# A change to a kernel

A Trainium2 kernel in raw Bass. Each change is traced through the code before it is run; then its result is given, and at the end why.

## The inputs

From the reference program:

~~~python
kernel_name = 'mk_cond_resid_d2_seqx_r8_3fe478'
~~~

The reference program's inputs, by name, type and shape:

~~~text
x: float32 [8, 128, 128]
itok_B_0_8: int32 [8]
itok_B_0_2: int32 [8]
L0_cond_W1: float32 [10, 128, 32]
L0_cond_b1: float32 [10, 32]
L0_cond_W2: float32 [10, 32, 128]
L0_cond_b2: float32 [10, 128]
L0_cond_gamma: float32 [10, 128]
L0_cond_beta: float32 [10, 128]
L1_cond_expert_wi: float32 [4, 128, 512]
L1_cond_expert_wo: float32 [4, 512, 128]
L1_cond_share_wi: float32 [3, 128, 512]
L1_cond_share_wo: float32 [3, 512, 128]
L1_cond_gate_vecs: float32 [3, 4]
L1_cond_gate_w1: float32 [512, 128]
L1_cond_gate_w2: float32 [128, 4]
~~~

## The kernel

This version passes the check below. Parts that the changes do not touch are left out, as marked.

~~~python
from contextlib import ExitStack
import concourse.bass as bass
from concourse import mybir
def conditional_residual_mlps(
    nc: bass.Bass,
    x: bass.AP,
    language: bass.AP,
    kind: bass.AP,
    W1: bass.AP,
    b1: bass.AP,
    W2: bass.AP,
    b2: bass.AP,
    gamma: bass.AP,
    beta: bass.AP,
    expert_wi: bass.AP,
    expert_wo: bass.AP,
    share_wi: bass.AP,
    share_wo: bass.AP,
    gate_vecs: bass.AP,
    gate_w1: bass.AP,
    gate_w2: bass.AP,
    out: bass.AP,
):
# ... lines 24 to 26 left out
    ALU = mybir.AluOpType
    ACT = mybir.ActivationFunctionType
    AX = mybir.AxisListType
    B, S, D = x.shape
    L, _, A = W1.shape
    E, _, F = expert_wi.shape
    SH = share_wi.shape[0]
    T = gate_vecs.shape[0]
    G = SH + 1
    P = 128
    HB = P // A
    NH = B // HB
    HT = HB * S
    FC = F // P
    M = SH + E
    EPS = 1e-5
    assert S == P and D == P and HT == 512 and E == T + 1 and NH == 2 and FC == 4
    ALL, PARTS = None, (0, 1)
    SIZES = (2, 3, 4)
    SLOT_OF = [(par, i) for par in range(2) for i in range(len(SIZES))]
    SLOTS = len(SLOT_OF)
    RUNS = ([("shared", 0, m, ALL) for m in range(SH - 1)]
# ... lines 49 to 51 left out
    SETS, RING = SH + SLOTS, 4
    BUFS = SH + RING
    NQ, NK = 2 * len(SIZES), B + 1
    STEPS = {0: {3: 3, 4: 3, 5: -3, 6: 3}, 1: {0: 1, 2: 1, 3: -2, 4: 4, 5: 1, 6: -2, 7: 1}, 2: {0: 4, 4: -4},
             3: {1: -2, 3: 2, 5: -2, 6: 2, 8: -2}, 4: {3: -2, 4: 2, 6: -2}, 5: {4: -2}}
    UNITS = [(r, c) for r in range(len(RUNS)) for c in range(FC)]
    FIRST_SLOT, END_SLOT = SH - 1, SH - 1 + SLOTS
    LAST = len(RUNS) - 1
    GATE_RUN = LAST - SH
    WARM = 8
    NBUF = 3
    AHEAD = NBUF - 1
    PAIR = 2
    PAIRS = B // PAIR
    GATES = [END_SLOT * FC + 6, (GATE_RUN + 1) * FC + 1]
    BY_POOL = (0, 1)
    MIXTURE_AT = [[(4 + i, i % G, 2 + i // G) for i in range(2 * G)],
                  [(4, 0, HB), (5, 0, HB + 1), (6, 1, HB), (7, 1, HB + 1), (9, 2, HB), (10, 2, HB + 1)]]
    E_AT = {(FIRST_SLOT + 3) * FC + 2 + b: [b] for b in range(B)}
    O_AT = {END_SLOT * FC + 2: [0, 1], END_SLOT * FC + 3: [2, 3], END_SLOT * FC + 4: [4]}
    O_AT.update({END_SLOT * FC + b: [b] for b in range(HB + 1, B)})
    SET_ORDER = [0, 1] + list(range(SH, SETS)) + [2]
    HIGH_AT = {2: [(3, 0)], 3: [(3, 1)], 6: [(4, 0)], 7: [(4, 1)], 9: [(5, 0)], 10: [(5, 1)]}
    for n, w in enumerate(SET_ORDER[5:]):
        HIGH_AT.update({(n + 3) * FC: [(w, 0)], (n + 3) * FC + 2: [(w, 1)]})
    RESULTS = {10: 0, 12: 1}
    ctx = ExitStack()
    with ctx:
        def sb(name, shape, dt=f32):
            return ctx.enter_context(nc.sbuf_tensor(name, shape, dt))
        def sem(name):
            return ctx.enter_context(nc.semaphore(name))
        x_in = sb("x_in", [P, B, D])
        lang_p = sb("lang_p", [P, B], i32)
        kind_p = sb("kind_p", [P, B], i32)
        W1s = sb("W1s", [P, B, A])
        W2z = sb("W2z", [P, NH, HB, D])
        b1_l = sb("b1_l", [L, A])
        par_l = sb("par_l", [L, 3, D])
        gv = sb("gv", [P, T, E])
        gw1 = sb("gw1", [P, G, D])
        gw2 = sb("gw2", [P, G])
        w_raw = sb("w_raw", [P, 2, BUFS, F])
        ident = sb("ident", [P, P])
        ones = sb("ones", [P, P])
        lang_no = sb("lang_no", [L, 1])
        one = sb("one", [1, 2])
        lang_f = sb("lang_f", [L, B])
        onehot = sb("onehot", [L, B])
        b1_c = sb("b1_c", [P, NH])
        cols_c = sb("cols_c", [P, 2, B])
        warm = sb("warm", [P, HT], mybir.dt.bfloat16)
        xT = sb("xT", [P, B * S])
        ha = sb("ha", [P, NH, S])
        xT_beta = sb("xT_beta", [P, B * S])
        z = sb("z", [P, B, D])
        stats = sb("stats", [P, B, 6])
        mv = sb("mv", [P, B, 2])
        minus_half = sb("minus_half", [P, PAIR])
        ve = sb("ve", [P, B])
        rstd = sb("rstd", [P, B])
        x1T = sb("x1T", [P, B * S])
        x1hl = sb("x1hl", [P, B, 2, S], f32r)
        xs = sb("xs", [P, B, 2, S], f32r)
        wh = sb("wh", [P, 2, SETS, F], f32r)
        wl = sb("wl", [P, 2, SETS, F], f32r)
# ... lines 118 to 132 left out
        N_TAB = B + 2 * NQ
# ... lines 134 to 138 left out
        es = sb("es", [P, 2, B, S])
        gprod = sb("gprod", [P, NH, HB, G])
        gmax = sb("gmax", [P, NH, HB])
        ge = sb("ge", [P, NH, HB, G])
# ... lines 143 to 150 left out
        bank = [ctx.enter_context(nc.psum_tensor(f"bank{n}", [P, 512], f32)) for n in range(8)]
        h_ps = bank[0:NBUF]
        b1_ps = bank[1]
        cols_ps = bank[0]
        acc = bank[3:5]
        xt_ps = [bank[5], bank[3]]
        w1_ps = bank[6]
        y_ps = [bank[7], bank[4], bank[5], bank[7]]
        zt_ps = [bank[1:3], [bank[6], bank[5]]]
        gh_ps = bank[6]
        gl_ps = gh_ps[:, P:]
        last_acc = bank[7]
        t_ps = [bank[5], bank[5], bank[0], bank[1]]
        s_lang, s_kind, s_b1in, s_par, s_gv, s_gate = (
            sem(n) for n in ("s_lang", "s_kind", "s_b1in", "s_par", "s_gv", "s_gate"))
        s_x = [sem(f"s_x_half{h}") for h in range(NH)]
        s_w1 = [sem(f"s_w1_half{h}") for h in range(NH)]
        s_w2 = [sem(f"s_w2_half{h}") for h in range(NH)]
        s_wi = [sem(f"s_wi{w}") for w in range(SETS)]
        s_wo = [sem(f"s_wo{w}") for w in range(SETS)]
        s_ident = sem("s_ident")
        s_gb = sem("s_gb")
        s_ones = sem("s_ones")
        s_langno = sem("s_langno")
        s_zero = sem("s_zero")
        s_onehot = sem("s_onehot")
        s_warm = sem("s_warm")
        s_one = sem("s_one")
        s_cols = sem("s_cols")
        s_colsc = sem("s_colsc")
        s_b1c = sem("s_b1c")
        s_b1p = sem("s_b1p")
        s_xt = sem("s_xt")
        s_xtc = [sem(f"s_xtc_half{h}") for h in range(NH)]
        s_ve = sem("s_ve")
        s_h0 = sem("s_h0")
        s_h0a = sem("s_h0a")
        s_y = sem("s_y")
        s_xb = sem("s_xb")
        s_stat = sem("s_stat")
        s_mv = sem("s_mv")
        s_rstd = sem("s_rstd")
        s_z = sem("s_z")
        s_zt = sem("s_zt")
        s_x1 = sem("s_x1")
        s_x1h = sem("s_x1h")
        s_x1l = sem("s_x1l")
        s_wh = [sem(f"s_wh{w}") for w in range(SETS)]
        s_wl = [sem(f"s_wl{w}") for w in range(SETS)]
        s_mm1 = sem("s_mm1")
# ... lines 201 to 206 left out
        s_seqno = sem("s_seqno")
# ... lines 208 to 227 left out
        def half(h):
            return slice(h * HB, (h + 1) * HB)
        def cols(h):
            return slice(h * HT, (h + 1) * HT)
        def seq(b):
            return slice(b * S, (b + 1) * S)
        def pair(n):
            return slice(n * PAIR * S, (n + 1) * PAIR * S)
        def on_all(row):
            return row.rearrange("(a b) -> a b", a=1).to_broadcast([P, B])
        def set_of(r):
            return RUNS[r][2] if RUNS[r][0] == "shared" else r - FIRST_SLOT + SH
        def buf(w):
            return w if w < SH else SH + (w - SH) % RING
        def place(k, what):
            return B + SLOTS * what + k
        def size(k):
            return SIZES[SLOT_OF[k][1]]
        def tokens(row, part):
            if part is ALL:
                return row
            n = S // len(PARTS)
            return row.rearrange("p (s t) -> p s t", t=S)[:, :, part * n:(part + 1) * n]
        def packed(row, r):
            run = RUNS[r]
            if run[0] == "shared":
                return row if run[3] is ALL else row[:, 0:HT // len(PARTS)].rearrange("p (s t) -> p s t", s=HB)
            return row[:, 0:size(run[1]) * S].rearrange("p (s t) -> p s t", t=S)
        def acc_of(r):
            if RUNS[r][0] != "shared":
                return packed(acc[r % 2][:, :], r)
            _, h, m, part = RUNS[r]
            return tokens((last_acc if part is not ALL and m == SH - 1 else acc[r % 2])[:, :], part)
        results = list(RESULTS.values()) + list(range(len(RESULTS), PAIRS))
        block = ctx.enter_context(nc.Block())
        def loaded(engine, name, row, tops):
            regs = [engine.alloc_register(f"{name}{n}") for n in range(len(tops))]
            engine.reg_load(regs, row)
            return [engine.snap(reg, min_val=0, max_val=top) for reg, top in zip(regs, tops)]
        def load_starts(engine):
            engine.wait_ge(s_tab, 1)
            return loaded(engine, "start", tab_i[0:1, place(0, 0):place(SLOTS, 0)], [B - size(k) for k in range(SLOTS)])
        def load_adapters(engine, h, js):
            first, last = h * HB + js[0], h * HB + js[-1]
            langs = loaded(engine, f"lang{first}_", lang_p[0:1, first:last + 1], [L - 1] * len(js))
            for j, lang in zip(js, langs):
                engine.dma_start(W1s[:, h * HB + j, :],
                                 W1[bass.ds(lang, 1), :, :].rearrange("l d a -> (l d) a")).then_inc(s_w1[h], 16)
            engine.wait_ge(s_zero, 1)
            for j, lang in zip(js, langs):
                engine.dma_start(W2z[A * j:A * j + A, h, j, :],
                                 W2[bass.ds(lang, 1), :, :].rearrange("l a d -> (l a) d")).then_inc(s_w2[h], 16)
        def load_wi(engine, w, src):
            if w >= SH + RING:
                engine.wait_ge(s_wl[w - RING], 2)
            engine.dma_start(w_raw[:, 0, buf(w), :], src).then_inc(s_wi[w], 16)
        def load_wo(engine, w, src):
            engine.dma_start(w_raw[:, 1, buf(w), :].rearrange("p (c d) -> p c d", d=D),
                             src.rearrange("(c p) d -> p c d", p=P)).then_inc(s_wo[w], 16)
        @block.sync
        def _(sp):
            sp.dma_start(lang_p[:, :], on_all(language)).then_inc(s_lang, 16)
            sp.dma_start(x_in[:, half(0), :], x[half(0), :, :].rearrange("b s d -> s b d")).then_inc(s_x[0], 16)
            sp.dma_start(kind_p[:, :], on_all(kind)).then_inc(s_kind, 16)
            sp.dma_start(x_in[:, half(1), :], x[half(1), :, :].rearrange("b s d -> s b d")).then_inc(s_x[1], 16)
            def load_slot(k):
                e = experts[k]
                load_wi(sp, SH + k, expert_wi[bass.ds(e, 1), :, :].rearrange("e d f -> (e d) f"))
                load_wo(sp, SH + k, expert_wo[bass.ds(e, 1), :, :].rearrange("e f d -> (e f) d"))
# ... lines 297 to 306 left out
            def placed(b):
                return xs[:, :, :, :].bitcast(f32)[:, bass.ds(ranks[b], 1), :, :]
            def given(b):
                return x1hl[:, b:b + 1, :, :].bitcast(f32)
            sp.wait_ge(s_x1h, PAIRS // 2)
            sp.wait_ge(s_x1l, PAIRS // 2)
            for b in range(HB):
                sp.dma_start(placed(b), given(b)).then_inc(s_xs, 16)
# ... lines 315 to 319 left out
            for k in range(RING, SLOTS):
                load_slot(k)
            sp.wait_ge(s_x1h, PAIRS)
            sp.wait_ge(s_x1l, PAIRS)
            for b in range(HB, B):
                sp.dma_start(given(b), placed(b)).then_inc(s_back, 16)
            for i, n in enumerate(results):
                b = slice(n * PAIR, (n + 1) * PAIR)
                sp.wait_ge(s_o, i + 1)
                sp.dma_start(out[b, :, :].rearrange("b s d -> s b d"), o_sb[:, b, :]).then_inc(s_store, 16)
            sp.wait_ge(s_store, 16 * PAIRS)
        @block.gpsimd
        def _(pool):
            chain = [0]
            def link(ins):
                chain[0] += 1
                ins.then_inc(s_pool, 1)
                pool.wait_ge(s_pool, chain[0])
            nc.gpsimd.iota(lang_no[:, :], pattern=[[0, 1]], base=0, channel_multiplier=1,
                           allow_small_or_imprecise_dtypes=True).then_inc(s_langno, 1)
            nc.gpsimd.iota(seq_no[:, :], pattern=[[1, NK]], base=0, channel_multiplier=0,
                           allow_small_or_imprecise_dtypes=True).then_inc(s_seqno, 1)
            link(nc.gpsimd.memset(ident[:, :], 0.0))
            nc.gpsimd.affine_select(out=ident[:, :], in_=ident[:, :], compare_op=ALU.not_equal, fill=1.0,
                                    base=0, pattern=[[-1, P]], channel_multiplier=1).then_inc(s_ident, 1)
            pool.dma_start(par_l[:, 0, :], b2).then_inc(s_par, 16)
            pool.dma_start(par_l[:, 1, :], gamma).then_inc(s_gb, 16)
            pool.dma_start(par_l[:, 2, :], beta).then_inc(s_gb, 16)
            pool.dma_start(gv[:, :, :].rearrange("p t e -> p (t e)"),
                           gate_vecs.rearrange("(o t) e -> o (t e)", o=1).to_broadcast([P, T * E])).then_inc(s_gv, 16)
            link(nc.gpsimd.memset(minus_half[:, :], -0.5))
            link(nc.gpsimd.memset(steps[:, :, :, :], 0.0))
            for q, at in STEPS.items():
                for k, v in at.items():
                    nc.gpsimd.memset(steps[:, :, q, k:k + 1], float(v)).then_inc(s_steps, 1)
            for par in range(2):
                nc.gpsimd.memset(steps[:, par, len(SIZES):, 0:1], 2.0 + par).then_inc(s_steps, 1)
            def inverse_deviation(n):
                pool.wait_ge(s_ve, n + 1)
                b = slice(n * PAIR, (n + 1) * PAIR)
                nc.gpsimd.tensor_tensor(rstd[:, b], ve[:, b], minus_half[:, :], ALU.pow).then_inc(s_rstd, 1)
            def weights_low(w, ks=(0, 1)):
                for k in ks:
                    pool.wait_ge(s_wh[w], k + 1)
                    nc.gpsimd.tensor_tensor(wl[:, k, w, :], w_raw[:, k, buf(w), :],
                                            wh[:, k, w, :].bitcast(f32), ALU.subtract).then_inc(s_wl[w], 1)
            def sequence_weights():
                pool.wait_ge(s_tab, 1)
                pool.wait_ge(s_gvq, 2)
                link(nc.gpsimd.tensor_tensor(gq[:, :, :], gq[:, :, :], gm[:, :].unsqueeze(2).to_broadcast([P, T, E]),
                                             ALU.mult))
                for par, ts, e in ((0, slice(0, 1), 0), (0, slice(1, 3), 2), (1, slice(0, 2), 1), (1, slice(2, 3), 3)):
                    n = ts.stop - ts.start
                    link(nc.gpsimd.tensor_tensor(picked[:, par, ts, :], of_type[:, ts, :],
                                                 gq[:, ts, e:e + 1].to_broadcast([P, n, B]), ALU.mult))
                link(nc.gpsimd.tensor_tensor(w_seq[:, :, :], picked[:, :, 0, :], picked[:, :, 1, :], ALU.add))
                nc.gpsimd.tensor_tensor(w_seq[:, :, :], w_seq[:, :, :], picked[:, :, 2, :], ALU.add).then_inc(s_wseq, 1)
            inverse_deviation(0)
            inverse_deviation(1)
# ... lines 379 to 386 left out
            for w in SET_ORDER[4:]:
                weights_low(w)
            pool.wait_ge(s_g, 1)
            for b in BY_POOL:
                link(nc.gpsimd.tensor_tensor(prod[:, :, :], mix[:, :, seq(b)],
                                             g[:, 0, b, :].unsqueeze(2).to_broadcast([P, G, S]), ALU.mult))
                link(nc.gpsimd.tensor_tensor(prod2[:, :, :], prod[:, 0:2, :], prod[:, 2:4, :], ALU.add))
                link(nc.gpsimd.tensor_tensor(prod1[:, 0, :], prod2[:, 0, :], prod2[:, 1, :], ALU.add))
                nc.gpsimd.tensor_tensor(comb[:, b, :], prod1[:, 0, :], x1T[:, seq(b)], ALU.add).then_inc(s_part, 1)
            pool.wait_ge(s_g, 2)
            n, b, j = PAIRS - 1, slice(B - PAIR, B), slice(HB - PAIR, HB)
            pool.wait_ge(s_out, LAST - 1)
            link(nc.gpsimd.tensor_tensor(prod[:, :, :].rearrange("p (i b) s -> p i b s", i=2),
                                         mix[:, 0:2, pair(n)].rearrange("p i (b s) -> p i b s", s=S),
                                         g[:, 1, j, 0:2].rearrange("p b i -> p i b").unsqueeze(3)
                                         .to_broadcast([P, 2, PAIR, S]), ALU.mult))
            link(nc.gpsimd.tensor_tensor(prod2[:, :, :], prod[:, 0:2, :], prod[:, 2:4, :], ALU.add))
            link(nc.gpsimd.tensor_tensor(prod1[:, :, :], prod2[:, :, :],
                                         x1T[:, pair(n)].rearrange("p (b s) -> p b s", s=S), ALU.add))
            pool.wait_ge(s_out, LAST)
            link(nc.gpsimd.tensor_tensor(prod[:, 0:2, :], mix[:, 2, pair(n)].rearrange("p (b s) -> p b s", s=S),
                                         g[:, 1, j, 2:3].to_broadcast([P, PAIR, S]), ALU.mult))
            nc.gpsimd.tensor_tensor(comb[:, b, :], prod1[:, :, :], prod[:, 0:2, :], ALU.add).then_inc(s_part, 1)
        @block.scalar
        def _(act):
            act.wait_ge(s_one, 1)
            nc.scalar.activation(one[:, 1:2], one[:, 0:1], ACT.Exp)
            act.dma_start(b1_l[:, :], b1).then_inc(s_b1in, 16)
            act.wait_ge(s_lang, 16)
            load_adapters(act, 0, (2, 3))
            load_wi(act, 0, share_wi[0, :, :])
            load_wo(act, 0, share_wo[0, :, :])
            def add_beta(h, js=range(HB)):
                act.wait_ge(s_colsc, 1)
                if h == 0:
                    act.wait_ge(s_xtc[0], 1)
                for b in (h * HB + j for j in js):
                    nc.scalar.activation(xT_beta[:, seq(b)], xT[:, seq(b)], ACT.Identity,
                                         bias=cols_c[:, 1, b:b + 1]).then_inc(s_xb, 1)
            def adapter_relu(h):
                act.wait_ge(s_h0, h + 1)
                act.wait_ge(s_b1c, 1)
                nc.scalar.activation(ha[:, h, :], w1_ps[:, seq(h)], ACT.Relu, bias=b1_c[:, h:h + 1]).then_inc(s_h0a, 1)
            def x1_high(n):
                act.wait_ge(s_x1, n + 1)
                if n >= PAIRS // 2:
                    for b in range(n * PAIR, (n + 1) * PAIR):
                        ins = nc.scalar.activation(xs[:, bass.ds(ranks[b], 1), 0, :],
                                                   x1T[:, seq(b)].rearrange("p (a s) -> p a s", a=1), ACT.Copy)
                    ins.then_inc(s_x1h, 1)
                    return
                nc.scalar.activation(x1hl[:, n * PAIR:(n + 1) * PAIR, 0, :],
                                     x1T[:, pair(n)].rearrange("p (b s) -> p b s", s=S), ACT.Copy).then_inc(s_x1h, 1)
            def weights_high(w, k):
                act.wait_ge((s_wi, s_wo)[k][w], 16)
                nc.scalar.activation(wh[:, k, w, :], w_raw[:, k, buf(w), :], ACT.Copy).then_inc(s_wh[w], 1)
            def hidden_high(u):
                act.wait_ge(s_mm1, u + 1)
                if u >= NBUF:
                    act.wait_ge(s_mm2, u - NBUF + 1)
                r = UNITS[u][0]
                nc.scalar.activation(packed(hh[:, u % NBUF, :], r), packed(h_ps[u % NBUF][:, :], r),
                                     ACT.Relu).then_inc(s_hh, 1)
            def shared_output(r):
                _, h, m, part = RUNS[r]
                act.wait_ge(s_mm2, (r + 1) * FC)
                dst, src = tokens(mix[:, 1 + m, cols(h)], part), acc_of(r)
                if r == GATE_RUN:
                    dst, src = dst[:, :, 0], src[:, :, 0]
                nc.scalar.activation(dst, src, ACT.Copy).then_inc(s_out, 1)
            def slot_output(r):
                act.wait_ge(s_mm2, (r + 1) * FC)
                k = RUNS[r][1]
                if SLOT_OF[k][1]:
                    act.wait_ge(s_out, r)
                nc.scalar.activation(es[:, SLOT_OF[k][0], bass.ds(starts[k], size(k)), :], acc_of(r),
                                     ACT.Copy).then_inc(s_out, 1)
            def gate_exp(h):
                act.wait_ge(s_gd, h + 1)
                nc.scalar.activation(ge[:, h, :, :], ge[:, h, :, :], ACT.Exp).then_inc(s_ge, 1)
            def result(n):
                act.wait_ge(s_ot, results.index(n) + 1)
                nc.scalar.activation(o_sb[:, n * PAIR:(n + 1) * PAIR, :].rearrange("p b d -> p (b d)"),
                                     t_ps[n][:, 0:PAIR * S], ACT.Copy).then_inc(s_o, 1)
            def gate_vec_exp():
                act.wait_ge(s_gvq, 1)
                nc.scalar.activation(gq[:, :, :], gq[:, :, :], ACT.Exp).then_inc(s_gve, 1)
# ... lines 474 to 478 left out
            act.wait_ge(s_xt, 2)
            nc.scalar.activation(xT[:, cols(1)], xt_ps[1][:, :], ACT.Copy).then_inc(s_xtc[1], 1)
            weights_high(0, 0)
            add_beta(0)
# ... lines 483 to 488 left out
            for u, (r, c) in enumerate(UNITS):
# ... lines 490 to 498 left out
                if r and c == (2 if r <= FIRST_SLOT else 1):
                    if RUNS[r - 1][0] == "shared":
                        shared_output(r - 1)
                    else:
                        slot_output(r - 1)
                for h in range(NH):
                    if u == GATES[h] + 3:
                        gate_exp(h)
# ... lines 507 to 509 left out
        @block.vector
        def _(dve):
            chain = [0]
            def link(ins):
                chain[0] += 1
                ins.then_inc(s_dve, 1)
                dve.wait_ge(s_dve, chain[0])
            nc.vector.memset(warm[:, :], 0.0).then_inc(s_warm, 1)
            nc.vector.memset(one[:, 0:1], 1.0).then_inc(s_one, 1)
            nc.vector.memset(W2z[:, :, :, :], 0.0).then_inc(s_zero, 1)
            nc.vector.memset(ones[:, :], 1.0).then_inc(s_ones, 1)
            dve.wait_ge(s_lang, 16)
            link(nc.vector.tensor_copy(lang_f[:, :], lang_p[0:L, :]))
            dve.wait_ge(s_langno, 1)
            nc.vector.tensor_scalar(onehot[:, :], lang_f[:, :], lang_no[:, :], None, ALU.is_equal).then_inc(s_onehot, 1)
            def tt(dst, a, b, op):
                link(nc.vector.tensor_tensor(dst, a, b, op))
            def stt(dst, a, scalar, b, op0, op1):
                link(nc.vector.scalar_tensor_tensor(out=dst, in0=a, scalar=scalar, in1=b, op0=op0, op1=op1))
            def total(dst, src):
                link(nc.vector.tensor_reduce(dst, src, AX.X, ALU.add))
            def one_seq(row):
                return row.rearrange("p (a s) -> p a s", a=1)
            def across(v, n):
                return v.unsqueeze(1).to_broadcast([P, n, v.shape[1]])
            def down(v, n):
                return v.unsqueeze(2).to_broadcast([P, v.shape[1], n])
            def sort_by_type():
                dve.wait_ge(s_kind, 16)
                dve.wait_ge(s_seqno, 1)
                no_b = seq_no[:, 0:B]
                link(nc.vector.tensor_copy(kind_f[:, :], kind_p[:, :]))
                tt(below[:, :, :], across(kind_f[:, :], 2), down(seq_no[:, 1:3], B), ALU.is_lt)
                total(split[:, :], below[:, :, :])
                tt(of_type[:, :, :], across(kind_f[:, :], T), down(seq_no[:, 0:T], B), ALU.is_equal)
                tt(reached[:, :, :], down(split[:, :], NK), across(seq_no[:, :], 2), ALU.is_ge)
                stt(key[:, :], kind_f[:, :], float(B), no_b, ALU.mult, ALU.add)
                tt(sq[:, :, :], across(key[:, :], B), down(key[:, :], B), ALU.is_lt)
                total(tab[:, 0:B], sq[:, :, :])
            def window_tables():
                dve.wait_ge(s_steps, sum(len(at) for at in STEPS.values()) + 2)
                tt(taken[:, :, :, :], steps[:, :, :, :], reached[:, :, :].unsqueeze(2).to_broadcast([P, 2, NQ, NK]),
                   ALU.mult)
                total(tab[:, B:].rearrange("p (w s i) -> p s w i", w=2, s=2),
                      taken[:, :, :, :].rearrange("p s (w i) k -> p s w i k", w=2))
                nc.vector.tensor_copy(tab_i[:, :], tab[:, :]).then_inc(s_tab, 1)
            def gate_vec_shift():
                dve.wait_ge(s_gv, 16)
                link(nc.vector.tensor_scalar(gv[:, :, :], gv[:, :, :], 10.0, None, ALU.mult))
                link(nc.vector.tensor_reduce(gm[:, :], gv[:, :, :], AX.X, ALU.max))
                nc.vector.tensor_tensor(gq[:, :, :], gv[:, :, :], gm[:, :].unsqueeze(2).to_broadcast([P, T, E]),
                                        ALU.subtract).then_inc(s_gvq, 1)
            def gate_vec_sum():
                dve.wait_ge(s_gve, 1)
                link(nc.vector.tensor_reduce(gs[:, :], gq[:, :, :], AX.X, ALU.add))
                nc.vector.reciprocal(gm[:, :], gs[:, :]).then_inc(s_gvq, 1)
            def load_ranks(lo, hi):
                dve.wait_ge(s_tab, 1)
                return dict(zip(range(lo, hi), loaded(dve, f"rank{lo}_", tab_i[0:1, lo:hi], [B - 1] * (hi - lo))))
            def norm_stats(n):
                dve.wait_ge(s_y, n + 1)
                for b in range(n * PAIR, (n + 1) * PAIR):
                    nc.vector.bn_stats(stats[:, b, :], y_ps[n][:, seq(b % PAIR)]).then_inc(s_stat, 1)
                for b in range(n * PAIR, (n + 1) * PAIR):
                    dve.wait_ge(s_stat, b + 1)
                    nc.vector.bn_aggr(mv[:, b, :], stats[:, b, :]).then_inc(s_mv, 1)
                dve.wait_ge(s_mv, PAIR * (n + 1))
                b = slice(n * PAIR, (n + 1) * PAIR)
                nc.vector.tensor_scalar(ve[:, b], mv[:, b, 1], EPS, None, ALU.add).then_inc(s_ve, 1)
            def norm_apply(n):
                dve.wait_ge(s_rstd, n + 1)
                for b in range(n * PAIR, (n + 1) * PAIR):
                    dve.wait_ge(s_mv, b + 1)
                    nc.vector.tensor_scalar(z[:, b, :], y_ps[n][:, seq(b % PAIR)], mv[:, b, 0:1], rstd[:, b:b + 1],
                                            ALU.subtract, ALU.mult).then_inc(s_z, 1)
            def x1_transposed(n):
                h, k = divmod(n, 2)
                dve.wait_ge(s_zt, n + 1)
                dve.wait_ge(s_xb, PAIR * (n + 1))
                for i in range(PAIR):
                    b = n * PAIR + i
                    ins = nc.vector.scalar_tensor_tensor(out=x1T[:, seq(b)], in0=zt_ps[h][k][:, seq(i)],
                                                         scalar=cols_c[:, 0, b:b + 1], in1=xT_beta[:, seq(b)],
                                                         op0=ALU.mult, op1=ALU.add)
                ins.then_inc(s_x1, 1)
            def x1_low(n):
                dve.wait_ge(s_x1h, n + 1)
                if n >= PAIRS // 2:
                    for b in range(n * PAIR, (n + 1) * PAIR):
                        place_b = bass.ds(ranks[b], 1)
                        ins = nc.vector.tensor_tensor(xs[:, place_b, 1, :], one_seq(x1T[:, seq(b)]),
                                                      xs[:, place_b, 0, :].bitcast(f32), ALU.subtract)
                    ins.then_inc(s_x1l, 1)
                    return
                b = slice(n * PAIR, (n + 1) * PAIR)
                nc.vector.tensor_tensor(x1hl[:, b, 1, :], x1T[:, pair(n)].rearrange("p (b s) -> p b s", s=S),
                                        x1hl[:, b, 0, :].bitcast(f32), ALU.subtract).then_inc(s_x1l, 1)
            def weights_low(m, k):
                dve.wait_ge(s_wh[m], k + 1)
                nc.vector.tensor_tensor(wl[:, k, m, :], w_raw[:, k, m, :], wh[:, k, m, :].bitcast(f32),
                                        ALU.subtract).then_inc(s_wl[m], 1)
            def hidden_low(u):
                dve.wait_ge(s_hh, u + 1)
                r = UNITS[u][0]
                nc.vector.scalar_tensor_tensor(out=packed(hl[:, u % NBUF, :], r),
                                               in0=packed(h_ps[u % NBUF][:, :], r), scalar=0.0,
                                               in1=packed(hh[:, u % NBUF, :].bitcast(f32), r), op0=ALU.max,
                                               op1=ALU.subtract).then_inc(s_hl, 1)
            def even_part(b):
                dve.wait_ge(s_out, FIRST_SLOT + len(SIZES))
                dve.wait_ge(s_wseq, 1)
                nc.vector.tensor_scalar(one_seq(mix[:, 0, seq(b)]), es[:, 0, bass.ds(ranks[b], 1), :],
                                        w_seq[:, 0, b:b + 1], None, ALU.mult).then_inc(s_ec_even, 1)
            def odd_part(b):
                dve.wait_ge(s_out, END_SLOT)
                dve.wait_ge(s_ec_even, b + 1)
                nc.vector.scalar_tensor_tensor(out=one_seq(mix[:, 0, seq(b)]), in0=es[:, 1, bass.ds(ranks[b], 1), :],
                                               scalar=w_seq[:, 1, b:b + 1], in1=one_seq(mix[:, 0, seq(b)]),
                                               op0=ALU.mult, op1=ALU.add).then_inc(s_ec, 1)
            def gate_products(h):
                dve.wait_ge(s_ga, h + 1)
                nc.vector.scalar_tensor_tensor(out=gprod[:, h, :, :],
                                               in0=gh_ps[:, 0:HB].unsqueeze(2).to_broadcast([P, HB, G]), scalar=0.0,
                                               in1=gw2[:, :].unsqueeze(1).to_broadcast([P, HB, G]), op0=ALU.max,
                                               op1=ALU.mult).then_inc(s_gp, 1)
            def gate_shift(h):
                dve.wait_ge(s_gl, h + 1)
                logits = gl_ps[:, 0:HB * G].rearrange("p (b g) -> p b g", g=G)
                link(nc.vector.tensor_reduce(gmax[:, h, :], logits, AX.X, ALU.max))
                nc.vector.tensor_tensor(ge[:, h, :, :], logits, gmax[:, h, :].unsqueeze(2).to_broadcast([P, HB, G]),
                                        ALU.subtract).then_inc(s_gd, 1)
            def gate_weights(h):
                dve.wait_ge(s_ge, h + 1)
                link(nc.vector.tensor_reduce(gsum[:, h, :], ge[:, h, :, :], AX.X, ALU.add))
                link(nc.vector.reciprocal(grec[:, h, :], gsum[:, h, :]))
                nc.vector.tensor_tensor(g[:, h, :, :], ge[:, h, :, :], grec[:, h, :].unsqueeze(2).to_broadcast([P, HB, G]),
                                        ALU.mult).then_inc(s_g, 1)
                dve.wait_ge(s_g, h + 1)
            done = {}
            def mixture_term(i, b):
                if b in done:
                    dve.wait_ge(s_dve, done[b])
                if i == 0:
                    dve.wait_ge(s_ec, b + 1)
                h, j = divmod(b, HB)
                ins = nc.vector.scalar_tensor_tensor(
                    out=comb[:, b, :], in0=mix[:, i, seq(b)] if h == 0 or i < G - 1 else last_acc[:, seq(j)],
                    scalar=g[:, h, j, i:i + 1], in1=comb[:, b, :] if i else x1T[:, seq(b)],
                    op0=ALU.mult, op1=ALU.add)
                if i == G - 1:
                    ins.then_inc(s_comb, 1)
                else:
                    chain[0] += 1
                    ins.then_inc(s_dve, 1)
                    done[b] = chain[0]
            dve.wait_ge(s_xt, 1)
            nc.vector.tensor_copy(xT[:, cols(0)], xt_ps[0][:, :]).then_inc(s_xtc[0], 1)
            dve.wait_ge(s_b1p, 1)
            nc.vector.tensor_copy(b1_c[:, :], b1_ps[:, 0:NH]).then_inc(s_b1c, 1)
            sort_by_type()
            window_tables()
            norm_stats(0)
            norm_stats(1)
            dve.wait_ge(s_cols, 1)
            nc.vector.tensor_copy(cols_c[:, :, :].rearrange("p n b -> p (n b)"), cols_ps[:, 0:2 * B]).then_inc(s_colsc, 1)
            norm_apply(0)
            norm_apply(1)
            dve.wait_ge(s_colsc, 1)
            x1_transposed(0)
            x1_transposed(1)
            x1_low(0)
# ... lines 681 to 683 left out
            for u, (r, c) in enumerate(UNITS):
# ... lines 685 to 704 left out
                for b in O_AT.get(u, ()):
                    odd_part(b)
                for h in range(NH):
                    if u == GATES[h] + 2:
                        gate_products(h)
# ... lines 710 to 718 left out
            for b in range(HB, B):
                if b == B - PAIR:
                    dve.wait_ge(s_part, len(BY_POOL) + 1)
                mixture_term(G - 1, b)
            dve.wait_ge(s_ot, PAIRS)
            dve.wait_ge(s_o, PAIRS - 1)
            nc.vector.tensor_copy(o_sb[:, B - PAIR:B, :].rearrange("p b d -> p (b d)"),
                                  t_ps[PAIRS - 1][:, 0:PAIR * S]).then_inc(s_o, 1)
        @block.tensor
        def _(pe):
            def transpose_x(h):
                pe.wait_ge(s_x[h], 16)
                for j in range(HB):
                    mm = nc.tensor.transpose(xt_ps[h][:, seq(j)], x_in[:, h * HB + j, :], ident[:, :])
                mm.then_inc(s_xt, 1)
            def adapter_in(h):
                pe.wait_ge(s_xtc[h], 1)
                pe.wait_ge(s_w1[h], 16 * HB)
                if h:
                    pe.wait_ge(s_h0a, h)
                for j in range(HB):
                    mm = nc.tensor.matmul(w1_ps[A * j:A * j + A, seq(h)], W1s[:, h * HB + j, :], xT[:, seq(h * HB + j)],
                                          start=True, stop=True, skip_group_check=True)
                mm.then_inc(s_h0, 1)
            def adapter_bias():
                for j in range(HB):
                    mm = nc.tensor.matmul(b1_ps[A * j:A * j + A, 0:NH], b1_l[:, :], onehot[:, j:B:HB],
                                          start=True, stop=True, skip_group_check=True)
                mm.then_inc(s_b1p, 1)
            def residual(n):
                if n == 2:
                    pe.wait_ge(s_xtc[0], 1)
                if n == 3:
                    pe.wait_ge(s_z, PAIR)
                nc.tensor.matmul(y_ps[n][:, pair(0)], ident[:, :], x_in[:, n * PAIR:(n + 1) * PAIR, :], start=True,
                                 stop=False, skip_group_check=True)
            def residual_bias(n):
                for i in range(PAIR):
                    b = n * PAIR + i
                    nc.tensor.matmul(y_ps[n][:, seq(i)], onehot[:, b:b + 1].to_broadcast([L, P]), par_l[:, 0, :],
                                     start=False, stop=False, skip_group_check=True)
            def adapter_out(h):
                pe.wait_ge(s_w2[h], 16 * HB)
                pe.wait_ge(s_h0a, h + 1)
                for k in range(2):
                    nc.tensor.matmul(y_ps[2 * h + k][:, pair(0)], ha[:, h, :], W2z[:, h, k * PAIR:(k + 1) * PAIR, :],
                                     start=False, stop=True, skip_group_check=True).then_inc(s_y, 1)
            def transpose_z(n):
                h, k = divmod(n, 2)
                pe.wait_ge(s_z, PAIR * (n + 1))
                if n == 2:
                    pe.wait_ge(s_h0a, 2)
                for i in range(PAIR):
                    mm = nc.tensor.transpose(zt_ps[h][k][:, seq(i)], z[:, n * PAIR + i, :], ident[:, :])
                mm.then_inc(s_zt, 1)
            def first_product(u):
                r, c = UNITS[u]
                run, w = RUNS[r], set_of(r)
                if c == 0 and r <= END_SLOT:
                    pe.wait_ge(s_wh[w], 1)
                    pe.wait_ge(s_wl[w], 1)
                if u == 0:
                    pe.wait_ge(s_x1h, PAIRS // 2)
                if run == ("slot", 0) and c == 0:
                    pe.wait_ge(s_xs, 16 * HB)
                    pe.wait_ge(s_x1h, PAIRS)
                    pe.wait_ge(s_x1l, PAIRS)
                if run == ("shared", 1, 0, PARTS[0]) and c == 0:
                    pe.wait_ge(s_back, 16 * HB)
                if u >= NBUF:
                    pe.wait_ge(s_hl, u - NBUF + 1)
                dst, chunk = packed(h_ps[u % NBUF][:, :], r), slice(c * P, (c + 1) * P)
                if run[0] == "slot":
                    high, low = (xs[:, bass.ds(starts[run[1]], size(run[1])), i, :] for i in range(2))
                else:
                    n = S // len(PARTS)
                    part = slice(0, S) if run[3] is ALL else slice(run[3] * n, (run[3] + 1) * n)
                    high, low = (x1hl[:, half(run[1]), i, part] for i in range(2))
                nc.tensor.matmul(dst, wh[:, 0, w, chunk], high, start=True, stop=False)
                nc.tensor.matmul(dst, wl[:, 0, w, chunk], high, start=False, stop=False)
                if u == 0:
                    pe.wait_ge(s_x1l, PAIRS // 2)
                nc.tensor.matmul(dst, wh[:, 0, w, chunk], low, start=False, stop=True).then_inc(s_mm1, 1)
            def second_product(u):
                r, c = UNITS[u]
                w, dst, chunk = set_of(r), acc_of(r), slice(c * P, (c + 1) * P)
                hi, lo = (packed(v[:, u % NBUF, :], r) for v in (hh, hl))
                if c == 0 and r <= END_SLOT:
# ... lines 807 to 813 left out
                pe.wait_ge(s_hl, u + 1)
                nc.tensor.matmul(dst, wh[:, 1, w, chunk], lo, start=False, stop=(c == FC - 1)).then_inc(s_mm2, 1)
            def gate_hidden(h):
                for i in range(G):
                    mm = nc.tensor.matmul(gh_ps[:, 0:HB], gw1[:, i, :], mix[:, i, cols(h)][:, 0:HT:S],
                                          start=(i == 0), stop=(i == G - 1))
                mm.then_inc(s_ga, 1)
            def gate_logits(h):
                pe.wait_ge(s_gp, h + 1)
                nc.tensor.matmul(gl_ps[:, 0:HB * G], ones[:, :], gprod[:, h, :, :].rearrange("p b g -> p (b g)"),
                                 start=True, stop=True).then_inc(s_gl, 1)
            def transpose_result(n):
                if n < PAIRS // 2 and results.index(n):
                    pe.wait_ge(s_o, results.index(n))
                for i in range(PAIR):
                    b, dst = n * PAIR + i, t_ps[n][:, seq(i)]
                    if b in BY_POOL:
                        pe.wait_ge(s_part, BY_POOL.index(b) + 1)
                    else:
                        pe.wait_ge(s_comb, b + 1 - len(BY_POOL))
                    mm = nc.tensor.transpose(dst, comb[:, b, :], ident[:, :])
                mm.then_inc(s_ot, 1)
            def raise_clock():
                for _ in range(WARM):
                    nc.tensor.matmul(acc[1][:, :], warm[:, 0:P], warm[:, :], start=True, stop=True)
            pe.wait_ge(s_warm, 1)
            raise_clock()
            pe.wait_ge(s_ident, 1)
            transpose_x(0)
            pe.wait_ge(s_onehot, 1)
            pe.wait_ge(s_b1in, 16)
            adapter_bias()
            residual(0)
            residual(1)
            pe.wait_ge(s_par, 16)
            residual_bias(0)
            adapter_in(0)
            residual_bias(1)
            adapter_out(0)
            transpose_x(1)
            pe.wait_ge(s_gb, 32)
            for n in (1, 2):
                mm = nc.tensor.matmul(cols_ps[:, (n - 1) * B:n * B], par_l[:, n, :], onehot[:, :],
                                      start=True, stop=True)
            mm.then_inc(s_cols, 1)
            residual(2)
            residual_bias(2)
            adapter_in(1)
            starts = load_starts(pe)
            transpose_z(0)
            residual(3)
            transpose_z(1)
            residual_bias(3)
            adapter_out(1)
            for u in range(AHEAD):
                first_product(u)
            for u, (r, c) in enumerate(UNITS):
                if u + AHEAD < len(UNITS):
                    first_product(u + AHEAD)
                for h in range(NH):
                    if u == GATES[h] + 1:
                        gate_logits(h)
                second_product(u)
                if u in (1, 2):
                    transpose_z(u + 1)
                for h in range(NH):
                    if u == GATES[h]:
                        pe.wait_ge(s_out, (END_SLOT + 1, GATE_RUN + 1)[h])
# ... lines 882 to 886 left out
                if u - GATES[0] in RESULTS:
                    transpose_result(RESULTS[u - GATES[0]])
            for n in range(PAIRS // 2, PAIRS):
                transpose_result(n)
_INS = ['x', 'itok_B_0_8', 'itok_B_0_2', 'L0_cond_W1', 'L0_cond_b1', 'L0_cond_W2', 'L0_cond_b2', 'L0_cond_gamma',
        'L0_cond_beta', 'L1_cond_expert_wi', 'L1_cond_expert_wo', 'L1_cond_share_wi', 'L1_cond_share_wo',
        'L1_cond_gate_vecs', 'L1_cond_gate_w1', 'L1_cond_gate_w2']
def kernel(**inputs):
# ... lines 895 to 897 left out
    from concourse.bass_utils import run_bass_kernel_spmd as _run
    nc = _bacc.Bacc("TRN2", target_bir_lowering=False, num_devices=1)
    arrays, args = {}, []
    for name in _INS:
        a = _np.ascontiguousarray(inputs[name])
        arrays[f"in_{name}_dram"] = a
        args.append(nc.dram_tensor(f"in_{name}_dram", a.shape, _mybir.dt.from_np(a.dtype), kind="ExternalInput").ap())
    shape = inputs['x'].shape
    args.append(nc.dram_tensor("out_0_dram", shape, _mybir.dt.from_np(_np.dtype('float32')),
# ... lines 907 to 911 left out
~~~

## The check

Each version is built for the chip and then run in the instruction-level simulator with its race detector on. The run must end, and the outputs must be finite and agree with the reference within bounds. A version can fail by a data race, a semaphore race, a deadlock, NaN or inf, wrong values, a read of memory that it has not written, or a refusal by the build. The simulator fills memory that was never written with NaN and refuses most reads of bytes that still belong to an earlier tile.

## Change 1, to the kernel above

~~~diff
--- before.py
+++ after.py
@@ -85,24 +85,24 @@
         lang_p = sb("lang_p", [P, B], i32)
         kind_p = sb("kind_p", [P, B], i32)
         W1s = sb("W1s", [P, B, A])
-        W2z = sb("W2z", [P, NH, HB, D])
+        W2z = sb("W2z", [P, PAIRS, PAIR, D])
         b1_l = sb("b1_l", [L, A])
-        par_l = sb("par_l", [L, 3, D])
+        par_l = sb("par_l", [L, 2, D])
         gv = sb("gv", [P, T, E])
         gw1 = sb("gw1", [P, G, D])
         gw2 = sb("gw2", [P, G])
         w_raw = sb("w_raw", [P, 2, BUFS, F])
         ident = sb("ident", [P, P])
         ones = sb("ones", [P, P])
-        lang_no = sb("lang_no", [L, 1])
+        lang_no = sb("lang_no", [P, 1])
         one = sb("one", [1, 2])
-        lang_f = sb("lang_f", [L, B])
-        onehot = sb("onehot", [L, B])
-        b1_c = sb("b1_c", [P, NH])
+        lang_f = sb("lang_f", [P, B])
+        onehot = sb("onehot", [P, B])
+        b1_c = sb("b1_c", [PAIR * A, PAIRS])
         cols_c = sb("cols_c", [P, 2, B])
         warm = sb("warm", [P, HT], mybir.dt.bfloat16)
         xT = sb("xT", [P, B * S])
-        ha = sb("ha", [P, NH, S])
+        ha = sb("ha", [P, PAIRS, S])
         xT_beta = sb("xT_beta", [P, B * S])
         z = sb("z", [P, B, D])
         stats = sb("stats", [P, B, 6])
@@ -185,6 +185,7 @@
         s_ve = sem("s_ve")
         s_h0 = sem("s_h0")
         s_h0a = sem("s_h0a")
+        s_hot = sem("s_hot")
         s_y = sem("s_y")
         s_xb = sem("s_xb")
         s_stat = sem("s_stat")
@@ -275,7 +276,8 @@
                                  W1[bass.ds(lang, 1), :, :].rearrange("l d a -> (l d) a")).then_inc(s_w1[h], 16)
             engine.wait_ge(s_zero, 1)
             for j, lang in zip(js, langs):
-                engine.dma_start(W2z[A * j:A * j + A, h, j, :],
+                n, i = divmod(h * HB + j, PAIR)
+                engine.dma_start(W2z[A * i:A * i + A, n, i, :],
                                  W2[bass.ds(lang, 1), :, :].rearrange("l a d -> (l a) d")).then_inc(s_w2[h], 16)
         def load_wi(engine, w, src):
             if w >= SH + RING:
@@ -335,16 +337,21 @@
                 chain[0] += 1
                 ins.then_inc(s_pool, 1)
                 pool.wait_ge(s_pool, chain[0])
-            nc.gpsimd.iota(lang_no[:, :], pattern=[[0, 1]], base=0, channel_multiplier=1,
-                           allow_small_or_imprecise_dtypes=True).then_inc(s_langno, 1)
+            for k in range(P // A):
+                nc.gpsimd.iota(lang_no[A * k:A * k + A, :], pattern=[[0, 1]], base=0, channel_multiplier=1,
+                               allow_small_or_imprecise_dtypes=True).then_inc(s_langno, 1)
             nc.gpsimd.iota(seq_no[:, :], pattern=[[1, NK]], base=0, channel_multiplier=0,
                            allow_small_or_imprecise_dtypes=True).then_inc(s_seqno, 1)
             link(nc.gpsimd.memset(ident[:, :], 0.0))
             nc.gpsimd.affine_select(out=ident[:, :], in_=ident[:, :], compare_op=ALU.not_equal, fill=1.0,
                                     base=0, pattern=[[-1, P]], channel_multiplier=1).then_inc(s_ident, 1)
-            pool.dma_start(par_l[:, 0, :], b2).then_inc(s_par, 16)
-            pool.dma_start(par_l[:, 1, :], gamma).then_inc(s_gb, 16)
-            pool.dma_start(par_l[:, 2, :], beta).then_inc(s_gb, 16)
+            pool.dma_start(par_l[:, 0, :], gamma).then_inc(s_gb, 16)
+            pool.dma_start(par_l[:, 1, :], beta).then_inc(s_gb, 16)
+            pool.wait_ge(s_zero, 1)
+            for i in range(PAIR):
+                k = A * (PAIR + i)
+                pool.dma_start(W2z[k:k + L, :, i, :], b2.rearrange("l (n d) -> l n d", n=1)
+                               .to_broadcast([L, PAIRS, D])).then_inc(s_par, 16)
             pool.dma_start(gv[:, :, :].rearrange("p t e -> p (t e)"),
                            gate_vecs.rearrange("(o t) e -> o (t e)", o=1).to_broadcast([P, T * E])).then_inc(s_gv, 16)
             link(nc.gpsimd.memset(minus_half[:, :], -0.5))
@@ -426,7 +433,9 @@
             def adapter_relu(h):
                 act.wait_ge(s_h0, h + 1)
                 act.wait_ge(s_b1c, 1)
-                nc.scalar.activation(ha[:, h, :], w1_ps[:, seq(h)], ACT.Relu, bias=b1_c[:, h:h + 1]).then_inc(s_h0a, 1)
+                for n in (2 * h, 2 * h + 1):
+                    nc.scalar.activation(ha[0:PAIR * A, n, :], w1_ps[0:PAIR * A, seq(n)], ACT.Relu,
+                                         bias=b1_c[:, n:n + 1]).then_inc(s_h0a, 1)
             def x1_high(n):
                 act.wait_ge(s_x1, n + 1)
                 if n >= PAIRS // 2:
@@ -519,9 +528,14 @@
             nc.vector.memset(W2z[:, :, :, :], 0.0).then_inc(s_zero, 1)
             nc.vector.memset(ones[:, :], 1.0).then_inc(s_ones, 1)
             dve.wait_ge(s_lang, 16)
-            link(nc.vector.tensor_copy(lang_f[:, :], lang_p[0:L, :]))
-            dve.wait_ge(s_langno, 1)
+            link(nc.vector.tensor_copy(lang_f[:, :], lang_p[:, :]))
+            dve.wait_ge(s_langno, P // A)
             nc.vector.tensor_scalar(onehot[:, :], lang_f[:, :], lang_no[:, :], None, ALU.is_equal).then_inc(s_onehot, 1)
+            dve.wait_ge(s_onehot, 1)
+            for i in range(PAIR):
+                rows = slice(A * (PAIR + i), A * (PAIR + i) + A)
+                nc.vector.tensor_copy(ha[rows, :, :], onehot[rows, i:B:PAIR].unsqueeze(2)
+                                      .to_broadcast([A, PAIRS, S])).then_inc(s_hot, 1)
             def tt(dst, a, b, op):
                 link(nc.vector.tensor_tensor(dst, a, b, op))
             def stt(dst, a, scalar, b, op0, op1):
@@ -665,7 +679,7 @@
             dve.wait_ge(s_xt, 1)
             nc.vector.tensor_copy(xT[:, cols(0)], xt_ps[0][:, :]).then_inc(s_xtc[0], 1)
             dve.wait_ge(s_b1p, 1)
-            nc.vector.tensor_copy(b1_c[:, :], b1_ps[:, 0:NH]).then_inc(s_b1c, 1)
+            nc.vector.tensor_copy(b1_c[:, :], b1_ps[0:PAIR * A, 0:PAIRS]).then_inc(s_b1c, 1)
             sort_by_type()
             window_tables()
             norm_stats(0)
@@ -735,14 +749,15 @@
                 pe.wait_ge(s_xtc[h], 1)
                 pe.wait_ge(s_w1[h], 16 * HB)
                 if h:
-                    pe.wait_ge(s_h0a, h)
+                    pe.wait_ge(s_h0a, PAIR)
                 for j in range(HB):
-                    mm = nc.tensor.matmul(w1_ps[A * j:A * j + A, seq(h)], W1s[:, h * HB + j, :], xT[:, seq(h * HB + j)],
+                    n, i = divmod(h * HB + j, PAIR)
+                    mm = nc.tensor.matmul(w1_ps[A * i:A * i + A, seq(n)], W1s[:, h * HB + j, :], xT[:, seq(h * HB + j)],
                                           start=True, stop=True, skip_group_check=True)
                 mm.then_inc(s_h0, 1)
             def adapter_bias():
-                for j in range(HB):
-                    mm = nc.tensor.matmul(b1_ps[A * j:A * j + A, 0:NH], b1_l[:, :], onehot[:, j:B:HB],
+                for i in range(PAIR):
+                    mm = nc.tensor.matmul(b1_ps[A * i:A * i + A, 0:PAIRS], b1_l[:, :], onehot[0:L, i:B:PAIR],
                                           start=True, stop=True, skip_group_check=True)
                 mm.then_inc(s_b1p, 1)
             def residual(n):
@@ -752,22 +767,20 @@
                     pe.wait_ge(s_z, PAIR)
                 nc.tensor.matmul(y_ps[n][:, pair(0)], ident[:, :], x_in[:, n * PAIR:(n + 1) * PAIR, :], start=True,
                                  stop=False, skip_group_check=True)
-            def residual_bias(n):
-                for i in range(PAIR):
-                    b = n * PAIR + i
-                    nc.tensor.matmul(y_ps[n][:, seq(i)], onehot[:, b:b + 1].to_broadcast([L, P]), par_l[:, 0, :],
-                                     start=False, stop=False, skip_group_check=True)
             def adapter_out(h):
                 pe.wait_ge(s_w2[h], 16 * HB)
-                pe.wait_ge(s_h0a, h + 1)
-                for k in range(2):
-                    nc.tensor.matmul(y_ps[2 * h + k][:, pair(0)], ha[:, h, :], W2z[:, h, k * PAIR:(k + 1) * PAIR, :],
+                if h == 0:
+                    pe.wait_ge(s_par, 16 * PAIR)
+                    pe.wait_ge(s_hot, PAIR)
+                for n in (2 * h, 2 * h + 1):
+                    pe.wait_ge(s_h0a, n + 1)
+                    nc.tensor.matmul(y_ps[n][:, pair(0)], ha[:, n, :], W2z[:, n, :, :],
                                      start=False, stop=True, skip_group_check=True).then_inc(s_y, 1)
             def transpose_z(n):
                 h, k = divmod(n, 2)
                 pe.wait_ge(s_z, PAIR * (n + 1))
                 if n == 2:
-                    pe.wait_ge(s_h0a, 2)
+                    pe.wait_ge(s_h0a, PAIRS)
                 for i in range(PAIR):
                     mm = nc.tensor.transpose(zt_ps[h][k][:, seq(i)], z[:, n * PAIR + i, :], ident[:, :])
                 mm.then_inc(s_zt, 1)
@@ -845,25 +858,20 @@
             adapter_bias()
             residual(0)
             residual(1)
-            pe.wait_ge(s_par, 16)
-            residual_bias(0)
-            adapter_in(0)
-            residual_bias(1)
-            adapter_out(0)
-            transpose_x(1)
             pe.wait_ge(s_gb, 32)
-            for n in (1, 2):
-                mm = nc.tensor.matmul(cols_ps[:, (n - 1) * B:n * B], par_l[:, n, :], onehot[:, :],
+            for n in range(2):
+                mm = nc.tensor.matmul(cols_ps[:, n * B:(n + 1) * B], par_l[:, n, :], onehot[0:L, :],
                                       start=True, stop=True)
             mm.then_inc(s_cols, 1)
+            adapter_in(0)
+            transpose_x(1)
+            adapter_out(0)
             residual(2)
-            residual_bias(2)
+            starts = load_starts(pe)
             adapter_in(1)
-            starts = load_starts(pe)
             transpose_z(0)
             residual(3)
             transpose_z(1)
-            residual_bias(3)
             adapter_out(1)
             for u in range(AHEAD):
                 first_product(u)
~~~

### Trace

1. Hunks in order.
- `W2z` becomes [P, PAIRS, PAIR, D]; `par_l` drops to two rows; `lang_no`, `lang_f`, `onehot` grow to P partitions; `b1_c` becomes [64, PAIRS]; `ha` becomes [P, PAIRS, S].
- New semaphore `s_hot`.
- `load_adapters`: W2 lands at `W2z[A*i:A*i+A, n, i, :]`.
- Pool: four iotas on `s_langno`; gamma and beta go to rows 0 and 1; b2 is broadcast into `W2z[k:k+L, :, i, :]` after `s_zero`, on `s_par`.
- `adapter_relu`: two activations per half, so `s_h0a` ends at 4.
- DVE: `s_langno` wait of 4; two copies of `onehot` into `ha`, on `s_hot`; `b1_c` copy of [64, 4].
- PE: `adapter_in`, `adapter_bias`, `adapter_out` and `transpose_z` re-indexed; `residual_bias` removed.
- PE order: `cols_ps` matmuls (bank 0) move up, `transpose_x(1)` (bank 3) moves before `adapter_out(0)`, `load_starts` before `adapter_in(1)`.

2. Constants. `HT == 512` and `S == 128` give HB = 4, A = 32, B = 8, PAIRS = 4. `lang_p` tops at L-1, and the passing `b1_l` is [L, A]. The input list gives `L0_cond_W1` as [10, 128, 32], so L = 10; the layout needs L ≤ 32. `W2z` stays 1024 floats per partition and `ha` grows by 1 KiB while `par_l` shrinks by 512 B.

3. Writers of `W2z`. The memset increments `s_zero`. W2 for b = 0..7 goes to (n, i) = (0,0), (0,1), ..., (3,1), in partitions 0:32 for i = 0 and 32:64 for i = 1. The b2 DMAs write partitions 64:64+L in slot i = 0 and 96:96+L in slot i = 1, for all n. Do these overlap? The partition ranges are disjoint, and both writers pass `wait_ge(s_zero, 1)` first. The b2 source repeats over n while each destination element is named once, which the Trainium skill's "DMA: Bandwidth & Descriptors" allows. The two DMAs share `s_par` and the only wait is for the full `16 * PAIR` = 32.

4. The one-hot rows. Each iota covers 32 partitions from 0, 32, 64, 96, with `channel_multiplier=1`, meant to give 0..31 in each. `onehot[p, b]` is then 1 where language b equals p mod 32. The Trainium skill does not say whether the iota channel counts from the operand's start partition; the four-way split with `base=0` reads as relative, and this stays a risk for values. `dve.wait_ge(s_langno, P // A)` is the full count 4. `dve.wait_ge(s_onehot, 1)` separates the `is_equal` write from the copies on the same engine.

5. Writers of `ha`. i = 0: rows 64:96, `onehot[rows, 0:8:2]` = sequences 0, 2, 4, 6 for n = 0..3. i = 1: rows 96:128, sequences 1, 3, 5, 7. Input and output begin on the same quadrant. ACT writes rows 0:64 of each n. All 128 rows of `ha[:, n, :]` are written before the read: `s_hot` ≥ 2 for the upper rows at h = 0, `s_h0a` ≥ n+1 for the lower.

6. The product. `y_ps[n][:, pair(0)]` gets `ha[:, n, :]` transposed times `W2z[:, n, :, :]`, 256 columns. For columns of slot 0, nonzero rows are 0:32 (W2 of b = 2n) and 64:64+L (b2), the latter selected by the one-hot of b = 2n. Slot 1 takes rows 32:64 and 96:96+L for b = 2n+1. Rows beyond L are zero in both operands. That reproduces the removed `residual_bias`. The removed block took only `pe.wait_ge(s_par, 16)` with it, now replaced by the wait for 32.

7. `adapter_in` and the bias. h = 0: j = 0..3 write `w1_ps[0:32, seq(0)]`, `[32:64, seq(0)]`, `[0:32, seq(1)]`, `[32:64, seq(1)]`. h = 1 writes `seq(2)`, `seq(3)`. Each is `start=True, stop=True`, so clearing the bank bits loses no partial sum and the data remain. `adapter_bias` gives `b1_ps[32i:32i+32, n]` = b1 of sequence 2n+i, matching `b1_c[:, n]`, [64, 1] against 64 output rows.

8. Bank 6 and `s_h0a`. ACT reads bank 6 twice per half. `adapter_in(1)` now waits `s_h0a` ≥ 2, both reads of half 0. `transpose_z(2)` writes `zt_ps[1][0]` = bank 6 after `s_h0a` ≥ 4, all four reads. `adapter_out`: n = 0..3 wait 1, 2, 3, 4. One engine increments by 1 per activation, so each value has one meaning. Any `s_h0a` use in omitted lines of kernel and second_product is not printed.

9. Bank 0 moved earlier. The `cols_ps` matmuls follow `pe.wait_ge(s_gb, 32)` and `s_onehot`; no printed access to bank 0 comes before. DVE copies after `s_cols`. The next PE write is `first_product(0)`, behind `s_x1h` ≥ 2, which follows `s_x1` and thus `dve.wait_ge(s_colsc, 1)`. Rows 0 and 1 are gamma and beta, matching `cols_c[:, 0]` and `cols_c[:, 1]`.

10. Bank 3 moved earlier. `transpose_x(1)` waits `s_x[1]`; ACT copies after `s_xt` ≥ 2. Is bank 3 used before? `acc[0]` is first written in `second_product`, well after `adapter_in(1)` has waited `s_xtc[1]`. `raise_clock` uses bank 4, which `residual(1)` overwrites in matmul order.

11. Deadlock from the new PE order? In the passing code PE runs `adapter_out(0)`, needing `s_h0a` ≥ 1, before `transpose_x(1)`, so ACT must issue `adapter_relu(0)` before `act.wait_ge(s_xt, 2)`, within omitted lines 474 to 478. That order still works: relu needs `s_h0` = 1 and `s_b1c`, both produced before `adapter_out(0)`. `load_starts` needs `s_tab`, from `window_tables`, which needs `s_steps` from Pool. Pool's new `wait_ge(s_zero, 1)` is met by DVE's third memset, which has no wait. DVE's `s_langno` wait is met by iotas issued before it. `s_gb` comes from DMAs issued ahead of the Pool wait.

12. Banks 5, 7, 1. `residual(2)` writes bank 5 after `s_xtc[0]`; `residual(3)` writes bank 7 after `s_z` ≥ 2; `transpose_z(0)` writes bank 1 after `s_z`, which DVE raises after its `b1_c` copy and linked instructions. These waits are unchanged. Accumulation bits: `residual(n)` opens with `start=True` on all quadrants, and no other start hits banks 7, 4, 5 between it and `adapter_out`; bank 5's `transpose_z(3)` comes later, after `s_z` ≥ 8.

13. Does the relu read of bank 6 for n = 1 collide with PE? While ACT reads it, PE writes bank 7 (`adapter_out`, n = 0) and bank 3; different banks. For n = 3 PE writes bank 5 (n = 2), again apart.

14. Weighing. No certain fault shows in the printed lines. The riskiest new access is the `adapter_out` matmul over `ha` and `W2z`, each with several writers; it is closed by `pe.wait_ge(s_par, 16 * PAIR)`, `pe.wait_ge(s_hot, PAIR)`, `s_w2[h]` and `pe.wait_ge(s_h0a, n + 1)`. The residual risks are the iota numbering on offset partitions and the broadcast b2 DMA. The forecast is a pass.

Verdict before the run: it passes the check (chance of passing: 80 in 100).

### Result

The version failed with a data race.

~~~text
RaceCondition: Serialization hazard (Pool instruction with Q7 core 0 writing SBUF partitions 32-47 then Pool instruction with Q7 core 2 writing SBUF partitions 32-47): the earlier instruction is Pool instruction #7 and engine Pool is only synchronized with Pool instructions through #4 when the current instruction issues; two Q7 cores both reading, or both writing, the same 16 SBUF partitions at the same time can corrupt data and hang the Pool engine (seen on trn2 hardware). Make the Pool engine wait for the earlier instruction's completion before it issues the current one.
Earlier instruction:
I-256 :  PL Iota out=[dt.float32@lang_no_set+32:[[1, 32], [1, 1]]] pattern=[[0, 1]] base=0 channel_multiplier=1  update:S[s_langno]++1
Current instruction:
I-259 :  PL Iota out=[dt.float32@seq_no_set:[[9, 128], [1, 9]]] pattern=[[1, 9]] base=0 channel_multiplier=0  update:S[s_seqno]++1
~~~

## Trying a fix

The message names two Pool iotas. The earlier, #7, writes `lang_no` from partition 32; the current one writes all 128 partitions of `seq_no`. Q7 cores are counted from the operand's start partition, so core 0 writes 32-47 in #7, while core 2 writes them in `seq_no`. Pool has waited only through #4. The change's loop `for k in range(P // A)` with `lang_no[A * k:A * k + A, :]` set this off: the old iota started at 0. The pieces at 64 and 96 have the same slip against `seq_no`; among themselves the four use cores 0 and 1 on different partitions. A Pool wait for all four `s_langno` increments before `seq_no` closes all three pairs, and covers `ident` and later full-height work. Moving `seq_no` first would only reverse the hazard. Other printed Pool compute operands start at 0.

~~~diff
--- before.py
+++ after.py
@@ -341,4 +341,5 @@
                 nc.gpsimd.iota(lang_no[A * k:A * k + A, :], pattern=[[0, 1]], base=0, channel_multiplier=1,
                                allow_small_or_imprecise_dtypes=True).then_inc(s_langno, 1)
+            pool.wait_ge(s_langno, P // A)
             nc.gpsimd.iota(seq_no[:, :], pattern=[[1, NK]], base=0, channel_multiplier=0,
                            allow_small_or_imprecise_dtypes=True).then_inc(s_seqno, 1)
~~~

`s_langno` reaches 4 only when all four iotas are complete, so no offset piece is in flight when `seq_no` starts. The increments precede the wait in Pool's stream and depend on no other engine, so no deadlock arises; DVE waits for the same full count. Space is unchanged. The remaining risk is a fault hidden behind this early stop, in the new `ha` rows, the broadcast of `b2` or a left-out wait on `s_h0a`. A pass is likely. Chance of passing: 85 in 100.

The patched version passed the check.

The pass confirms that the Pool wait on all four `s_langno` increments closes the reported pair, and that no second fault was hidden behind it in this check; the patched version was not run on a chip. The patch cures the fault by a real order and keeps the whole change. It gives up the overlap between the `lang_no` iotas and the Pool instructions after them.

## Why change 1 failed

The deciding rule comes from the message: two Q7 cores must not both write, or both read, the same 16 partitions at once, even in different tensors. The Trainium skill's "GPSIMD Engine Reference" agrees that consecutive Pool instructions are no barrier between cores. The kernel before the change had the same unwaited pair of iotas, but its `lang_no` iota began at partition 0, so the same core served the shared partitions in both. The message reports corruption and hangs on trn2 for such pairs.

The trace in hindsight. Step 4 visited the four iotas but asked only about their values and their DVE consumer: "`dve.wait_ge(s_langno, P // A)` is the full count 4." That wait orders DVE, not Pool. No step looked at the next Pool instruction, the `seq_no` iota, which issues with no `link` or `pool.wait_ge` before it.

Step 4 itself read the channel as counted from the operand's start partition. It did not ask whether the Q7 core assignment shifts the same way. The offset starts and the missing wait are both printed.

Step 14's forecast of a pass was therefore false, and so was its choice of the `adapter_out` matmul as the riskiest new access. Its "No certain fault shows in the printed lines" missed this pair, although the core assignment that makes it a fault is not in the printed code. Its two residual risks, iota numbering and the b2 broadcast, are left as they were by the patched version, which passes in the simulator; that settles nothing about the chip.

To carry over. When a change gives a Pool compute instruction an operand that starts at a partition other than 0, check the neighbouring Pool instructions that touch those partitions from a different start. Two writes, or two reads, of the same 16 partitions by different cores are the hazard, even in different tensors; a read of what another core wrote needs a wait or an explicit drain too. Look for a Pool wait that covers the earlier instruction's completion, or an explicit Pool drain, between them; a wait that only another engine makes does not count, unless Pool in turn waits for something that this engine does after it.
